# A change to a kernel

A Trainium2 kernel in raw Bass. Each change is traced through the code before it is run; then its result is given, and at the end why.

## The inputs

From the reference program:

~~~python
kernel_name = 'mk_rec_standalone_d1_rec_r8_705aee'
_drawn_inputs = setup_inputs
def setup_inputs(seed: int=0):
    np.random.seed(seed)
    _w = jnp.asarray
    def _rec_inputs():
        import jax
        import jax.numpy as jnp
        _rk = jax.random.key(seed)
        r_input = jax.random.randint(jax.random.fold_in(_rk, 1), (512, 200), 23, 149997, jnp.int32)
        return r_input
    r_input = _rec_inputs()
    def _L0_rec_setup():
        import jax, jax.numpy as jnp
        import numpy as np
        NTOKEN = 18750
        NINP = 64
        NHID = 2 * NINP
        NEDGE = 300000
        B, L = (64, 200)
        def gcn_conv(x, W, b, src, dst, n):
            h = x @ W
            deg = jnp.zeros((n,), h.dtype).at[dst].add(1.0) + 1.0
            dinv = jax.lax.rsqrt(deg)
            norm = dinv[src] * dinv[dst]
            agg = jax.ops.segment_sum(h[src] * norm[:, None], dst, num_segments=n)
            return agg + h * (dinv * dinv)[:, None] + b
        key = jax.random.key(seed)
        ks = jax.random.split(key, 8)
        def xavier(k, shape):
            scale = (2.0 / (shape[0] + shape[1])) ** 0.5
            return scale * jax.random.normal(k, shape, jnp.float32)
        emb = xavier(ks[0], (NTOKEN, NINP)).at[0].set(0.0)
        W1 = xavier(ks[1], (NINP, NHID))
        b1 = jnp.zeros((NHID,), jnp.float32)
        W2 = xavier(ks[2], (NHID, NINP))
        b2 = jnp.zeros((NINP,), jnp.float32)
        edge_index = jax.random.randint(ks[3], (2, NEDGE), 0, NTOKEN, dtype=jnp.int32).astype(jnp.int64)
        inp = jax.random.randint(ks[4], (B, L), 0, NTOKEN, dtype=jnp.int32).astype(jnp.int64)
        input_timestamp = jax.random.randint(ks[5], (B, L), 0, 37500, dtype=jnp.int32).astype(jnp.int64)
        return {'emb': emb, 'W1': W1, 'b1': b1, 'W2': W2, 'b2': b2, 'input': inp, 'input_timestamp': input_timestamp, 'edge_index': edge_index}
    _L0_rec_all = _L0_rec_setup()
    _L0_rec_in = {k: v for k, v in _L0_rec_all.items() if k in ('emb', 'W1', 'b1', 'W2', 'b2', 'input_timestamp', 'edge_index')}
    del _L0_rec_all
    return {'r_input': r_input, 'L0_rec_emb': _L0_rec_in['emb'], 'L0_rec_W1': _L0_rec_in['W1'], 'L0_rec_b1': _L0_rec_in['b1'], 'L0_rec_W2': _L0_rec_in['W2'], 'L0_rec_b2': _L0_rec_in['b2'], 'L0_rec_input_timestamp': _L0_rec_in['input_timestamp'], 'L0_rec_edge_index': _L0_rec_in['edge_index']}
def setup_inputs(seed=0):
    import zlib
    import numpy as np
    out = dict(_drawn_inputs(seed))
    spreads = {'L0_rec_b1': (0.0, 0.1), 'L0_rec_b2': (0.0, 0.1)}
    factors = {'L0_rec_emb': 8.0, 'L0_rec_W1': 8.0}
    for name, (base, spread) in spreads.items():
        noise = np.random.default_rng([zlib.crc32(name.encode()), seed]).standard_normal(out[name].shape)
        drawn = base * np.exp(spread * noise) if base else spread * noise
        out[name] = jnp.asarray(drawn.astype(out[name].dtype))
    for name, factor in factors.items():
        out[name] = (out[name] * factor).astype(out[name].dtype)
    return out
~~~

## The kernel

This version passes the check below. Parts that the changes do not touch are left out, as marked.

~~~python
import struct
from contextlib import ExitStack
import concourse.bass as bass
from concourse import mybir
ALU = mybir.AluOpType
ACT = mybir.ActivationFunctionType
AX = mybir.AxisListType
F32 = mybir.dt.float32
BF16 = mybir.dt.bfloat16
I32 = mybir.dt.int32
I16 = mybir.dt.int16
P = 128
NODES, F, HID, EDGES = 18750, 64, 128, 300000
# ... lines 14 to 23 left out
BLOCKS = -(-NODES // P)
BB = 8
NBATCH = 19
PADB = BB * NBATCH
FULLB = NODES // P
TAIL = NODES - FULLB * P
PARTS = 3
ROW = PARTS * F
ARENA = 260 * ROW
# ... lines 33 to 50 left out
SUP, SPE, WIN = 2, 74, 4
CELLS = 37
ST = SPE * CELLS
# ... lines 54 to 57 left out
PER_CELL = WIN * PER_Q
HALF_U = OU // 2
OT = 2 * SPE
BT = 8
HB = BT // 2
NB = -(-ST // BT)
GT = -(-ST // P)
# ... lines 65 to 68 left out
UR = 8
# ... lines 70 to 72 left out
PT = 2 * BT
# ... lines 74 to 82 left out
ROWTOP = SPE * SUP * P + 255
SLOT = SUP * P
NROWS = BLOCKS * P
# ... lines 86 to 90 left out
def groups_with(column):
    for groups in range(1, SPE):
# ... lines 93 to 95 left out
    return SPE
GROUPS = [groups_with(BOUNDS[q + 1] - 1) for q in range(EG)]
REACH = [min(groups * SLOT, NROWS) for groups in GROUPS]
# ... lines 99 to 101 left out
assert BOUNDS[-1] == USED and BOUNDS[EG] == EARLY_COLS
def gcn_program(nc, r_input, emb, w1, b1, w2, b2, edges, out):
    table = nc.dram_tensor("table", (PADB * P, ROW), BF16, kind="Internal").ap()
# ... lines 105 to 107 left out
    table1 = nc.dram_tensor("table1", (BLOCKS * P, ROW), BF16, kind="Internal").ap()
# ... lines 109 to 111 left out
    with ctx:
        def sb(name, shape, dt):
            return ctx.enter_context(nc.sbuf_tensor(name, shape, dt))
        def sem(name):
            return ctx.enter_context(nc.semaphore(name))
        arena = sb("arena", [P, ARENA], BF16)
        xtab = arena[:, 0:PADB * ROW]
        xtab4 = xtab.rearrange("p (b a f) -> p b a f", a=PARTS, f=F)
        acc = arena[:, PADB * ROW:PADB * ROW + 2 * PADB * F].bitcast(F32)
        acc3 = acc.rearrange("p (b f) -> p b f", f=F)
        raw = xtab.bitcast(I32)
# ... lines 123 to 126 left out
        temp = arena[:, PADB * ROW + 2 * FREE_FROM * F:PADB * ROW + 2 * FULLB * F].bitcast(F32)
# ... lines 128 to 134 left out
        o_rows = flags_at[:, 0:CELLS * PER_CELL]
# ... lines 136 to 139 left out
        qrow = own_at[:, GT * PER_CELL:GT * PER_CELL + 2 * WIN * QROW].rearrange("p (n e) -> p n e", n=2)
        tail = arena[:, PADB * ROW + 2 * PADB * F:ARENA].bitcast(F32)
# ... lines 142 to 159 left out
        oh = sb("oh", [P, max(5 * BLOCKS * HH, DEEP * BT * SUP * P)], BF16)
        grow_t = sb("grow_t", [P, max(4 * P * HH, DEEP * BT * ROW)], BF16)
        steps_oh = [grow_t[:, n * P * HH:(n + 1) * P * HH] for n in range(4)]
        block_oh = [oh[:, n * BLOCKS * HH:(n + 1) * BLOCKS * HH] for n in range(5)]
# ... lines 164 to 167 left out
        more_blocks = raw[:, MORE_AT:MORE_AT + 3 * BLOCKS * HH // 2].bitcast(BF16)
        block_oh += [more_blocks[:, n * BLOCKS * HH:(n + 1) * BLOCKS * HH] for n in range(3)]
        grow = grow_t[:, 0:DEEP * BT * ROW].rearrange("p (s e) -> p s e", s=DEEP)
        dwin = oh[:, 0:DEEP * BT * SUP * P].rearrange("p (s h e t) -> p s h e t", s=DEEP, h=HB, t=TT)
        zring = sb("zring", [P, RING, ROW], BF16)
# ... lines 173 to 188 left out
        ends = sb("ends", [P, GT, WIN], I32)
# ... lines 190 to 195 left out
        begin = sb("begin", [P, GT, WIN], I32)
        within = sb("within", [P, WIN], F32)
# ... lines 198 to 206 left out
        xpart = half[:, 0:UR * SUP * ROW // 2].bitcast(BF16).rearrange("p (n k a f) -> p n k a f", n=UR, k=SUP, a=PARTS)
        xres = res[:, :, :].rearrange("p n f -> p (n f)")[:, 0:UR * SUP * F].rearrange("p (n f) -> p n f", n=UR)
# ... lines 209 to 220 left out
        zero = sb("zero", [P, BLOCKS], BF16)
# ... lines 222 to 251 left out
        py = psum[2:4]
        by_steps, by_lanes = psum[7][:, 0:BLOCKS], psum[7][:, 256:256 + BLOCKS]
# ... lines 254 to 309 left out
        gmm = sem("gmm")
        evac = sem("evac")
# ... lines 312 to 322 left out
        x_tr = sem("x_tr")
        x_ends = sem("x_ends")
        x_oh = sem("x_oh")
        x_mm = sem("x_mm")
        x_chain = sem("x_chain")
        held = sem("held")
        setup_mm = sem("setup_mm")
        w_turned = sem("w_turned")
        w_made = sem("w_made")
        node_tr = sem("node_tr")
        node_zt = sem("node_zt")
        node_mm = sem("node_mm")
        node_x = sem("node_x")
        node_h = sem("node_h")
        rest_mm = sem("rest_mm")
        unit_sum = sem("unit_sum")
        unit_x = sem("unit_x")
        unit_hi = sem("unit_hi")
        unit_res = sem("unit_res")
# ... lines 342 to 348 stand in the diff
        picked = sem("picked")
        deal_ready = sem("deal_ready")
        deal_out = sem("deal_out")
        deal_in = sem("deal_in")
        last_in = sem("last_in")
        fill_ready = sem("fill_ready")
        filled = sem("filled")
        out_idx = sem("out_idx")
        round_done = sem("round_done")
# ... lines 358 to 364 stand in the diff
        CUT = 3 * COLS
        def cut_last():
            what, stride, src, dst, before, wide, cut = steps[-1]
            assert what == "exchange" and stride < COLS
            steps[-1] = (what, stride, src, dst, before, wide, CUT)
            return done + (0 if cut else 2)
        for k in range(1, SB + 1):
            if k == 7:
                steps.append(("sign", k - 1, cur, other, done, ALL, 0))
                done, cur, other = done + 1, other, cur
            for bit in range(k - 1, -1, -1):
                if k < 7:
                    steps.append(("two ways", (1 << bit, 1 << (k - 1 - bit)), cur, other, done, ALL, 0))
                    done, cur, other = done + 4, other, cur
                    continue
                fresh = k >= 8 and bit in (k - 1, 6)
                if fresh:
                    done = cut_last()
                    turns.append((done, cur, CHUNKS))
# ... lines 384 to 418 left out
        for i, what in enumerate(steps):
# ... lines 420 to 422 left out
        TURN_STEP = [i for i, what in enumerate(steps) if what[0] in ("from_l", "from_t", "units")]
# ... lines 424 to 426 left out
        assert TURN_STEP[LAST_TURN + 1] > DEG_AT + 6
# ... lines 428 to 432 left out
        def open_batch(sl):
            return CELLS * sl // BT
        def close_batch(sl):
            return (CELLS * (sl + 1) - 1) // BT
# ... lines 437 to 446 left out
        assert prep_at(EARLY) - 3 > RANKED
# ... lines 448 to 461 left out
        LATE = [sl for sl in range(SPE) if close_batch(sl) - 2 < LISTED]
        FETCHES = [(max(prep_at(g) - 4, 0), "rank", g, 0) for g in range(2, GT)]
        FETCHES += [(max(prep_at(g) - 1, 0), "cell", g, 0) for g in range(1, GT)]
        FETCHES += [(prep_at(g) + 2, "quarter", g, q) for g in range(1, GT) for q in range(1, WIN)]
        FETCHES += [(ROUND_AT + LIST_STEP * (u // 8) - 1, "unit", u, 0) for u in range(OU)]
        FETCHES.sort(key=lambda fetch: fetch[0])
        def planned(layer):
            due = {}
            for sl in range(SPE):
                if layer or sl not in LATE:
                    for part in range(2):
                        due.setdefault(close_batch(sl) - 2 + part, []).append(("o", sl, part))
            late = {}
            if layer == 0:
                for sl in LATE:
                    at = LISTED + 4 + LATE_STEP * LATE.index(sl)
                    late[at] = sl
                    due[at] = due.get(at, []) + [("m", sl, part) for part in range(2)]
            items = [due.get(j, []) for j in range(NB)]
            assert sum(len(now) for now in items) == OT
            return items, late
        PLAN, MINI = zip(*(planned(layer) for layer in range(2)))
        ITEMS = [[item for now in plan for item in now] for plan in PLAN]
        FIRST_ITEM = [[sum(len(now) for now in plan[:j]) for j in range(NB + 1)] for plan in PLAN]
        NI = len(ITEMS[0])
        def first_block(sl):
            return (sl - 1) % SPE * SUP
        def group_of(b):
            return (b // SUP + 1) % SPE
        def units_of(layer):
            late = {sl: at for at, sl in MINI[layer].items()}
            units = [(first_block(sl), min(SUP, BLOCKS - first_block(sl)), late[sl] + 3 if sl in late else close_batch(sl) + 2)
                     for sl in range(SPE)]
            return sorted(((b, n, min(at, NB)) for b, n, at in units), key=lambda unit: unit[2])
        UNITS = [units_of(layer) for layer in range(2)]
        NU = len(UNITS[0])
        LAG = 9
        assert all(b[2] - a[2] > LAG + 1 or b[2] == NB for a, b in zip(UNITS[0], UNITS[0][UR:]))
# ... lines 500 to 506 stand in the diff
            return 16 * (TAB1[n] + sum(len(stores(b, blocks)) for b, blocks, _ in UNITS[1][n:upto:UR]))
        def units_for(q):
            own = [u for u, (b, n, at) in enumerate(UNITS[1]) if b * P < REACH[q]]
            return max(own) + 1
        UPTO = [units_for(q) for q in range(EG)]
        STORED_AT = [UNITS[1][upto - 1][2] + 10 for upto in UPTO]
        FILL_FROM, FILL_STEP, FILLS = 20, 3, RT // FILL
        SCATTER_AT = FILL_FROM + FILL_STEP * FILLS
        TAKEN_AT = [[j for j in range(NB) for _ in PLAN[layer][j]] for layer in range(2)]
        def issued(layer):
            gathers = [(HB * STORED_AT[SET_OF[t]], t) for t in range(EARLY_COLS)] if layer else []
            scatters, fetches = [], [] if layer else list(FETCHES)
            out, i = [], 0
            for slot in range(HB * NB):
                at = slot * STEP[layer]
                half = int(at)
                if at > HB * NB - AHEAD:
                    break
                if i < NI and at >= HB * (TAKEN_AT[layer][i] - LEAD):
                    out.append((half, "rows", i, 0))
                    i += 1
                elif fetches and at >= HB * fetches[0][0]:
                    out.append((half,) + fetches.pop(0)[1:])
                elif gathers and at >= gathers[0][0]:
                    t = gathers.pop(0)[1]
                    out.append((half, "gather", t, 0))
                    if t + 1 in BOUNDS:
                        scatters += [(max(HB * SCATTER_AT, at + 10 * HB), n) for n in COLS_OF[SET_OF[t]]]
                elif scatters and at >= scatters[0][0]:
                    out.append((half, "scatter", scatters.pop(0)[1], 0))
                elif layer and i < NI and (i < RING or HB * (TAKEN_AT[layer][i - RING] + 2) <= at):
                    out.append((half, "rows", i, 0))
                    i += 1
            assert i == NI and not fetches
# ... lines 541 to 545 left out
        def units_at(layer, j):
            return [(u, b, n) for u, (b, n, at) in enumerate(UNITS[layer]) if at == j]
# ... lines 548 to 560 left out
        def bank_plan(layer):
# ... lines 562 to 574 left out
            for j in range(NB):
                for guest in guests_at(layer, j):
                    guest_at[guest] = take(j, guest, j + 4)
                for x in range(HB * j + AHEAD, HB * (j + 1) + AHEAD):
                    if x < HB * NB:
# ... lines 580 to 594 left out
        def _(sp):
# ... lines 596 to 612 left out
            for g in range(NBATCH):
                sp.wait_ge(lo_done, g + 1)
                sp.dma_start(table[g * BB * P:(g + 1) * BB * P, :].rearrange("(b p) f -> p b f", p=P),
                             xtab[:, g * BB * ROW:(g + 1) * BB * ROW].rearrange("p (b f) -> p b f", f=ROW)).then_inc(tab_out, 16)
# ... lines 617 to 627 left out
            def deal_load(lo):
                sp.wait_ge(deal_out, 32)
                n = min(WRAP, DONE8 - lo)
                sp.dma_start(deal[:, lo:lo + n],
                             bass.AP(tensor=dealt.tensor, offset=lo, ap=[[DONE8, P], [DONE8 + 1, n], [1, 1]]),
# ... lines 633 to 636 left out
            def list_load():
                sp.wait_ge(over_out, 16)
                sp.dma_start(o_rows[0:SPE, :], over[0:ST, :].rearrange("(d w) e -> d (w e)", w=CELLS)).then_inc(o_in, 16)
            def unit_out(layer, u, b, n):
                if layer == 0:
                    sp.wait_ge(unit_lo, u + 1)
                    sp.dma_start(table1[b * P:(b + n) * P, :].rearrange("(b p) f -> p b f", p=P),
                                 xpart[:, u % UR, 0:n, :, :].rearrange("p b a f -> p b (a f)")).then_inc(tab1_out[u % UR], 16)
                else:
                    sp.wait_ge(unit_x, NU + u + 1)
                    sp.wait_ge(tab1_out[u % UR], rows_out(u, u % UR))
                    for b1, n1, row in stores(b, n):
                        sp.dma_start(nodes[row:row + n1 * P, :].rearrange("(b p) f -> p b f", p=P),
                                     acc3[:, b1:b1 + n1, :]).then_inc(tab1_out[u % UR], 16)
            rows = out.rearrange("a b f -> (a b) f").rearrange("(p r t) f -> p r (t f)", p=P, t=FILL)
            def fill_part(i):
                if i == 0:
                    sp.wait_ge(tab1_out[LAST_UNIT % UR], rows_out(LAST_UNIT + 1, LAST_UNIT % UR))
                    sp.dma_start(lrow[:, :], nodes[LAST_AT:LAST_AT + 1, :].to_broadcast([P, F])).then_inc(last_in, 16)
                else:
                    sp.wait_ge(fill_ready, 1)
                    sp.dma_start(rows[:, i - 1, :], fill).then_inc(filled, 16)
            def sources_in(layer, p):
                sp.wait_ge(s_ready, layer * NP + max(p - RBUFS + 1, 0) + FREE)
                if layer == 0:
                    sp.wait_ge(rel_out, 16 * (p * PT // P + 1))
# ... lines 663 to 668 stand in the diff
                for p in range(NB):
                    if layer == 0:
                        for name, g in prep_steps(p - 6):
                            if name == "rel":
                                rel_store(g)
                        if p == LIST_AT + 1:
                            list_rows()
                        if p == LIST_AT + 5:
                            list_load()
                        if p == DEAL_AT + 7:
                            deal_store()
                        if p - DEAL_AT - 10 in range(0, 3 * len(DEALS), 3):
                            deal_load(DEALS[(p - DEAL_AT - 10) // 3])
                    for unit in units_at(layer, p - 7 - lag):
                        unit_out(layer, *unit)
                    if p % 2 == 0 and (layer == 0 or p // 2 >= RBUFS):
                        sources_in(layer, p // 2)
# ... lines 686 to 703 stand in the diff
            pool.iota(io_r[:, :], pattern=[[1, RT]], base=0, channel_multiplier=0).then_inc(iotas, 1)
            pool.iota(it_y[:, 0:1], pattern=[[1, 1]], base=0, channel_multiplier=1).then_inc(iotas, 1)
            pool.iota(iorep[:, :, :], pattern=[[1, SUP * P], [0, TT]], base=0, channel_multiplier=0,
                      allow_small_or_imprecise_dtypes=True).then_inc(iotas, 1)
            pool.iota(cell[:, :], pattern=[[P, GT]], base=0, channel_multiplier=1).then_inc(iotas, 1)
            pool.wait_ge(hist_oh, AT_ONCE // 2 + 1)
            pool.iota(sgn_t[:, 6, :], pattern=[[0, P]], base=0, channel_multiplier=0,
                      allow_small_or_imprecise_dtypes=True).then_inc(iotas, 1)
            for k in range(7, SB):
                dst, bits, q = sgn_l[:, k - 7, :], SB - 7, k - 7
                pattern = [[0, 1 << (bits - 2 - q)], [1, 2], [1, 2]] if q < bits - 1 else [[1, 2]]
                if k == 0:
                    pattern[2] = [0, 2]
                if q:
                    pattern = pattern + [[0, 1 << q]]
                pool.iota(dst, pattern=[d for d in pattern if d[1] > 1], base=0, channel_multiplier=0,
                          allow_small_or_imprecise_dtypes=True).then_inc(iotas, 1)
            flat = line.rearrange("t e -> (t e)").rearrange("(n a) -> n a", a=1)
# ... lines 722 to 740 left out
            def unit_keys(u):
                pool.wait_ge(units_ready, u // 8 + 1)
                pool.indirect_dma_start(
                    out=o_keys[0:SPE, u * UNIT:(u + 1) * UNIT], out_offset=None, in_=flat,
                    in_offset=bass.IndirectOffsetOnAxis(ap=o_pos[0:SPE, u:u + 1], axis=0)).then_inc(units_in, 16)
# ... lines 746 to 748 left out
            for q in range(1, WIN):
                quarter_rows(0, q)
            result = out.rearrange("a b f -> (a b) f")
            def early_gather(t):
# ... lines 753 to 755 left out
                if t in BOUNDS:
                    for n in range(UR):
                        pool.wait_ge(tab1_out[n], rows_out(UPTO[SET_OF[t]], n))
# ... lines 759 to 776 left out
            for layer in range(2):
                rows_of = (table, table1)[layer]
                if layer == 0:
                    pool.wait_ge(tab_out, 16 * NBATCH)
                else:
                    for n in range(UR):
                        pool.wait_ge(tab1_out[n], 16 * TAB1[n])
                listed = layer > 0
                for half, what, n, q in ISSUED[layer]:
                    if half:
                        pool.wait_ge(gmm, HB * layer * NB + half)
# ... lines 788 to 799 left out
                    else:
                        if not listed:
                            pool.wait_ge(o_sources, 1)
                            listed = True
                        kind, blk, part = ITEMS[layer][n]
                        col = part * SPE + blk
                        pool.wait_ge(zmm, layer * NI + n + 1)
                        pool.indirect_dma_start(
                            out=zring[:, n % RING, :], out_offset=None, in_=rows_of,
                            in_offset=bass.IndirectOffsetOnAxis(ap=sidx[:, col:col + 1], axis=0)).then_inc(gathered[n % RING], 16)
                if layer:
                    for n in range(UR):
                        pool.wait_ge(tab1_out[n], rows_out(NU, n))
                    for what in (late_gather, scatter):
                        for t in range(EARLY_COLS, USED):
                            what(t)
                    for q in range(QG):
                        pool.wait_ge(put[q], 2 * 16 * len(COLS_OF[q]))
                if layer == 0:
# ... lines 819 to 824 stand in the diff
                        pool.wait_ge(x_idx, t + (layer * ALL + 1))
                        pool.sem_inc(held, 1)
                        pool.indirect_dma_start(
                            out=zring[:, 0, :], out_offset=None, in_=rows_of,
                            in_offset=bass.IndirectOffsetOnAxis(ap=xsrc[:, 0:1], axis=0)).then_inc(x_got[layer], 16)
                    pool.wait_ge(x_sums, layer + 1)
                    if layer == 0:
                        for n in range(UR):
                            pool.wait_ge(tab1_out[n], 16 * TAB1[n])
# ... lines 834 to 840 stand in the diff
                                           acc3[:, b:b + n, :]).then_inc(x_out, 16)
                        pool.wait_ge(x_out, X_ROWS)
                        pool.dma_start(fill.rearrange("p (t f) -> p t f", f=F),
                                       nodes[LAST_AT:LAST_AT + 1, :].unsqueeze(1).to_broadcast([P, FILL, F])).then_inc(x_out, 16)
                        pool.wait_ge(x_out, X_ROWS + 16)
                        pool.dma_start(result.rearrange("(p r t) f -> p r (t f)", p=P, t=FILL),
                                       fill.unsqueeze(1).to_broadcast([P, RT // FILL, FILL * F])).then_inc(x_out, 16)
                        pool.wait_ge(x_out, X_ROWS + 32)
                        pool.sem_inc(round_done, 1)
                        with pool.Fori(0, RCOLS // ROUND) as r:
                            pool.wait_ge(out_idx, r + 1)
                            pool.sem_inc(held, 1)
                            for t in range(ROUND):
                                pool.indirect_dma_start(
                                    out=acc[:, t * F:(t + 1) * F], out_offset=None, in_=nodes,
                                    in_offset=bass.IndirectOffsetOnAxis(ap=oidx[:, 0, t:t + 1], axis=0)).then_inc(gathered[t // OG], 16)
                            for q in range(QG):
                                pool.wait_ge(gathered[q], (r + 1) * (16 * OG) + 16 * ring_used(2, q))
                                pool.sem_inc(held, 1)
# ... lines 860 to 869 left out
                pool.sem_inc(redone, 1)
        @block.scalar
        def _(act):
# ... lines 873 to 883 left out
            def lanes(lo, up):
                for s, n in enumerate(LANES_BY_ACT):
                    if lo <= n < up:
# ... lines 887 to 961 left out
            for layer in range(2):
                for j in range(NB + LAG):
                    if j < NB:
                        act.wait_ge(ymm, layer * NB + j + 1 - DEEP + FREE)
                        for h in range(HB):
                            act.wait_ge(gmm, HB * layer * NB + HB * j + h + 1)
                            act.activation(grow[:, (layer * NB + j) % DEEP, h * 2 * ROW:(h + 1) * 2 * ROW],
                                           psum[HALF_BANK[layer][HB * j + h][0]][:, 0:2 * ROW],
# ... lines 970 to 976 left out
                    if layer == 0:
                        for u, b, n in units_at(0, j - 3):
                            act.wait_ge(unit_x, u + 1)
                            if u >= UR:
                                act.wait_ge(tab1_out[u % UR], 16 * (u // UR))
                            act.activation(xpart[:, u % UR, 0:n, 0, :], acc3[:, b:b + n, :], ACT.Copy).then_inc(unit_hi, 1)
                        for u, b, n in units_at(0, j - 5):
                            act.wait_ge(unit_res, u + 1)
                            act.activation(xpart[:, u % UR, 0:n, 1, :], b3(xres[:, u % UR, 0:n * F]), ACT.Copy).then_inc(unit_mid, 1)
        @block.tensor
        def _(pe):
# ... lines 988 to 1018 left out
            def degrees():
                pe.wait_ge(deg_steps, 1)
                pe.matmul(psum[5][:, 0:BLOCKS], diff[:, :], stepsum[:, 0:BLOCKS], start=True, stop=True).then_inc(setup_mm, 1)
# ... lines 1022 to 1057 left out
            for n, (ready, src, units) in enumerate(turns):
# ... lines 1059 to 1076 left out
                if n == LAST_TURN:
                    assert n + 1 == NBATCH
# ... lines 1079 to 1095 left out
            def bank_free(what, n):
                if what == "half" and n >= 0:
                    pe.wait_ge(evac, HB * layer * NB + n + 1 + FREE)
                if what == "turn":
                    pe.wait_ge(targets_ready, n + 1)
                if what == "mini":
                    pe.wait_ge(mini_out, n + 1)
                if what == "over":
                    pe.wait_ge(o_sources, 1)
                if what == "flag":
                    pe.wait_ge(flag_ready, 1)
            turn_cells(0)
            many = None
            for layer in range(2):
                tab_seen = [0]
                def table_to(blk):
                    while layer and tab_seen[0] < len(PIECES) and blk >= (PIECES[tab_seen[0] - 1][1] if tab_seen[0] else 0):
                        pe.wait_ge(tab_in[tab_seen[0]], 16)
                        tab_seen[0] += 1
                out_of = {}
                for i, item in enumerate(ITEMS[layer]):
                    out_of[item] = i % OHRING
                place = {item: i for i, item in enumerate(ITEMS[layer])}
                def gather(j, t):
                    c = j * BT + t
                    w = c % CELLS
                    table_to(min(w * WIN + WIN, BLOCKS) - 1)
                    bank = psum[HALF_BANK[layer][HB * j + t // 2][0]]
                    for q in range(WIN):
                        mm = pe.matmul(bank[q * ROOM:(q + 1) * ROOM, t % 2 * ROW:(t % 2 + 1) * ROW],
                                       s_oh[:, j // 2 % SBUFS, (j % 2 * BT + t) * P + q * ROOM:(j % 2 * BT + t) * P + (q + 1) * ROOM],
                                       xtab[:, (w * WIN + q) * ROW:(w * WIN + q + 1) * ROW], start=True, stop=True)
                    if t % 2:
                        mm.then_inc(gmm, 1)
                def sums(sl, k):
                    return py[sl % 2][:, k * ROW:(k + 1) * ROW]
                def own_rows(sl):
                    b = first_block(sl)
                    table_to(min(b + SUP, BLOCKS) - 1)
                    pe.matmul(py[sl % 2][:, 0:SUP * ROW], ident_h[:, :], xtab[:, b * ROW:(b + SUP) * ROW], start=True, stop=False)
                def rows_in(item):
                    i = place[item]
                    pe.wait_ge(gathered[i % RING], 16 * (i // RING + 1 + ring_used(layer, i % RING)))
                    return i % RING
                def surplus(j):
                    mini = []
                    for item in PLAN[layer][j]:
                        kind, blk, n = item
# ... lines 1144 to 1151 left out
                    if mini:
                        bank, before = GUEST_BANK[layer][("mini", LATE.index(MINI[layer][j]))]
                        bank_free(*before)
                        pt = psum[bank]
                        ring = [rows_in(item) for item in mini]
                        for k in range(SUP):
                            for n, u in enumerate(ring):
                                mm = pe.matmul(pt[:, k * ROW:(k + 1) * ROW], ooh[:, out_of[mini[n]], k * P:(k + 1) * P], zring[:, u, :],
                                               start=(n == 0), stop=(n == 1))
                                if k == SUP - 1:
                                    mm.then_inc(zmm, 1)
                def scatter(j, t):
                    c = j * BT + t
                    if c >= ST:
                        return
                    sl, w = c // CELLS, c % CELLS
                    if w == 0:
                        own_rows(sl)
                    for k in range(SUP):
                        mm = pe.matmul(sums(sl, k), dwin[:, (layer * NB + j) % DEEP, t // TT, k * P:(k + 1) * P, t % TT],
                                       grow[:, (layer * NB + j) % DEEP, t * ROW:(t + 1) * ROW],
# ... lines 1173 to 1178 stand in the diff
                    if x and x % (2 * HB) == 0:
                        pe.wait_ge(s_ready, layer * NP + FREE + x // (2 * HB) + 1)
                    for t in (x % HB * 2, x % HB * 2 + 1):
                        gather(x // HB, t)
                for x in range(AHEAD):
                    gather_half(x)
                for j in range(NB):
                    pe.wait_ge(d_ready, layer * NB + j + 1)
                    if layer == 0:
                        for name, g in prep_steps(j):
                            if name == "rel":
                                turn_cells(g)
                        if j == OVER_AT:
                            pe.wait_ge(o_ready, 1)
                            pe.wait_ge(targets_ready, GT)
                            bank, before = GUEST_BANK[0][("over", 0)]
                            bank_free(*before)
                            for h in range(2):
                                mm = pe.transpose(psum[bank][:, h * SPE:(h + 1) * SPE], o_keys[0:SPE, h * P:(h + 1) * P], ident[0:SPE, 0:SPE])
# ... lines 1198 to 1205 left out
                    for x in range(HB * j + AHEAD, HB * j + AHEAD + HB):
                        if x < HB * NB:
                            gather_half(x)
                    for h in range(HB):
                        pe.wait_ge(evac, HB * layer * NB + HB * j + h + 1 + FREE)
# ... lines 1211 to 1239 left out
        def _(dve):
# ... lines 1241 to 1256 left out
            def one_hots(n):
                if n >= BLOCK_BUFS:
                    dve.wait_ge(hist_mm, n - BLOCK_BUFS + 1)
                compared(block_oh[n % BLOCK_BUFS], dhi, BLOCKS, n).then_inc(hist_oh, 1)
# ... lines 1261 to 1291 left out
            link(dve.tensor_scalar(group[:, :], group[:, :], float(SPE + 1), None, ALU.min))
            link(dve.scalar_tensor_tensor(out=cell_f[:, :], in0=group[:, :], scalar=-float(CELLS), in1=cc, op0=ALU.mult, op1=ALU.add))
            link(dve.tensor_scalar(bound[:, :], cell_f[:, :], float(WIN), 256.0, ALU.mult, ALU.add))
# ... lines 1295 to 1297 left out
            for q in range(WIN):
# ... lines 1299 to 1319 left out
            link(dve.tensor_scalar(key_b.bitcast(F32), key_a, float(SPE - 1), -float(SPE), ALU.is_equal, ALU.mult))
# ... lines 1321 to 1334 left out
            def deg_step(i):
                if i == 0:
                    dve.wait_ge(counted, 1)
                    link(dve.tensor_copy(stepsum[:, 0:BLOCKS], by_steps))
                    dve.sem_inc(deg_steps, 1)
                    note(dve.tensor_scalar(deg[:, 0:BLOCKS], by_lanes, 1.0, None, ALU.add))
                    link(dve.tensor_scalar(minus_h, ident[:, :], -1.0, None, ALU.mult))
                if i == 2:
                    dve.wait_ge(setup_mm, 4)
                    link(dve.scalar_tensor_tensor(out=deg[:, 0:BLOCKS], in0=psum[5][:, 0:BLOCKS], scalar=0.5, in1=deg[:, 0:BLOCKS],
# ... lines 1345 to 1347 left out
                if i == 4:
# ... lines 1349 to 1354 left out
                    note(dve.memset(dinv[:, BLOCKS:PADB], 0.0))
                    link(dve.tensor_scalar(dinv[:, FULLB:BLOCKS], rowf[:, :], float(TAIL), dinv[:, FULLB:BLOCKS], ALU.is_lt, ALU.mult))
# ... lines 1357 to 1385 left out
            def exchange(src, dst, stride, lo, up):
                a, b = (x[:, lo:up].rearrange("p (g t s) -> p g t s", t=2, s=stride) for x in (src, dst))
# ... lines 1388 to 1390 left out
            for i, (what, k, src, dst, before, wide, cut) in enumerate(steps):
# ... lines 1392 to 1408 left out
                elif what == "exchange":
                    for lo, up in ((0, cut), (cut, wide)) if cut else ((0, wide),):
                        if came:
                            came(lo // COLS, up // COLS)
                        exchange(src, dst, k, lo, up)
# ... lines 1414 to 1439 left out
            assert n_turn == LAST_TURN + EARLY_ROUNDS
# ... lines 1441 to 1468 left out
            def quarters(g):
                dve.wait_ge(cell_in[g % 2], 16 * (g // 2 + 1))
                for q in range(WIN - 1):
                    link(dve.tensor_scalar(beyond[:, 0:SEEN], qrow[:, g % 2, 0:SEEN], ends_f[:, WIN * g + q:WIN * g + q + 1], 0.0,
                                           ALU.is_lt, ALU.add, accum_out=within[:, q:q + 1]))
                note(dve.tensor_scalar(bad[:, g:g + 1], qrow[:, g % 2, SEEN - 1:SEEN], ends_f[:, WIN * g + WIN - 2:WIN * g + WIN - 1], None,
                                       ALU.is_lt))
                link(dve.tensor_tensor(begin[:, g, 1:WIN], within[:, 0:WIN - 1], begin[:, g, 0:1].to_broadcast([P, WIN - 1]), ALU.add))
                dve.sem_inc(quarter_ready, 1)
            def sources(g):
                rows = qrow[:, g % 2, :].rearrange("p (q e) -> p q e", e=QROW)
                end = ends_f[:, WIN * g:WIN * (g + 1)].unsqueeze(2)
                src4, after4 = (x.rearrange("p (q e) -> p q e", q=WIN) for x in (src_of, beyond[:, 0:P]))
                on4, at4 = (x.rearrange("p (q e) -> p q e", q=WIN) for x in (unit_on, unit_at))
                lead4 = rows[:, :, ROOM:QROW].rearrange("p q (u e) -> p q u e", e=UNIT)[:, :, :, 0]
                dve.wait_ge(quarter_in[g % 2], 16 * (WIN - 1) * (g // 2 + 1))
# ... lines 1485 to 1487 left out
                note(dve.tensor_copy(turn_row[:, g % 2, :].rearrange("p (q e) -> p q e", q=WIN), rows[:, :, 0:ROOM]))
                note(dve.tensor_scalar(src4, rows[:, :, 0:ROOM].bitcast(I32), 9, P - 1, ALU.logical_shift_right, ALU.bitwise_and))
                note(dve.tensor_tensor(after4, rows[:, :, 0:ROOM], end.to_broadcast([P, WIN, ROOM]), ALU.is_ge))
                note(dve.tensor_tensor(on4, lead4, end.to_broadcast([P, WIN, PER_Q]), ALU.is_lt))
                note(dve.tensor_tensor(at4, begin[:, g, :].unsqueeze(2).to_broadcast([P, WIN, PER_Q]),
                                       unit_off[:, :].unsqueeze(1).to_broadcast([P, WIN, PER_Q]), ALU.add))
                link(dve.tensor_tensor(bad[:, GT + WIN * g:GT + WIN * (g + 1)], rows[:, :, QROW - 1], ends_f[:, WIN * g:WIN * (g + 1)], ALU.is_lt))
# ... lines 1495 to 1544 left out
            def unit_round(n):
                of = o_list[0:SPE, n * 8:(n + 1) * 8]
                if n == 0:
                    dve.wait_ge(o_in, 16)
                link(dve.max(of, o_rows[0:SPE, :]))
                note(dve.tensor_copy(o_pos[0:SPE, n * 8:(n + 1) * 8], of))
                link(dve.match_replace(o_rows[0:SPE, :], of, o_rows[0:SPE, :], 0.0))
                dve.sem_inc(units_ready, 1)
                if n == ROUNDS - 1:
                    link(dve.max(top8[0:SPE, :], o_rows[0:SPE, :]))
                    link(dve.tensor_scalar(bad[0:SPE, BAD_LIST:BAD_LIST + 1], top8[0:SPE, 0:1], 0.0, None, ALU.is_gt))
            def unit_masks():
                keys_of = o_keys[0:SPE, :]
                of4 = keys_of.rearrange("p (u e) -> p u e", e=UNIT)
                ids, same = o_rows[0:SPE, 0:OU * UNIT].bitcast(I32), o_rows[0:SPE, OU * UNIT:2 * OU * UNIT]
                ids4, same4 = (x.rearrange("p (u e) -> p u e", e=UNIT) for x in (ids, same))
                live = o_rows[0:SPE, 2 * OU * UNIT:2 * OU * UNIT + OU]
                dve.wait_ge(units_in, 16 * OU)
                link(dve.tensor_scalar(ids, keys_of.bitcast(I32), 16, None, ALU.logical_shift_right))
                note(dve.tensor_scalar(live, o_list[0:SPE, :], 0.0, None, ALU.is_gt))
                link(dve.tensor_tensor(same4, ids4, ids4[:, :, 0:1].to_broadcast([SPE, OU, UNIT]), ALU.is_equal))
                link(dve.tensor_tensor(same4, same4, live.unsqueeze(2).to_broadcast([SPE, OU, UNIT]), ALU.mult))
# ... lines 1567 to 1612 left out
            assert PICK_AT > LIST_AT + 2 and FLAG_AT + 20 < NB
            dve.wait_ge(w_made, 3)
            for layer in range(2):
                def s_build(p):
                    dve.wait_ge(srow_in[p % RBUFS], 16 * (layer * len(range(p % RBUFS, NP, RBUFS)) + p // RBUFS + 1))
                    if p >= SBUFS:
                        dve.wait_ge(gmm, HB * layer * NB + 2 * HB * (p - SBUFS + 1))
                    dve.tensor_scalar(s_oh[:, p % SBUFS, :], srow[:, p % RBUFS, :], rowf[:, 0:1], None, ALU.is_equal).then_inc(s_ready, 1)
                def y_out(sl):
                    b = first_block(sl)
                    dve.tensor_reduce(acc3[:, b:b + SUP, :],
                                      py[sl % 2][:, 0:SUP * ROW].rearrange("p (k a f) -> p k f a", a=PARTS, f=F), AX.X,
                                      ALU.add).then_inc(y_evac, 1)
                def late_out(sl):
                    pt = psum[GUEST_BANK[0][("mini", LATE.index(sl))][0]]
                    b = first_block(sl)
                    dve.wait_ge(zmm, RING + max(i for i, item in enumerate(ITEMS[0]) if item[:2] == ("m", sl)) + 1)
                    link(dve.tensor_reduce(tmp[:, :, :], pt[:, 0:SUP * ROW].rearrange("p (k a f) -> p k f a", a=PARTS, f=F), AX.X, ALU.add))
                    dve.wait_ge(y_evac, sl + 1)
                    rows = acc3[:, b:b + SUP, :]
                    dve.tensor_tensor(rows, rows, tmp[:, :, :], ALU.add).then_inc(mini_out, 1)
                def taken_out(j0, j1):
                    for sl in range(SPE):
                        if j0 <= close_batch(sl) < j1:
                            y_out(sl)
# ... lines 1638 to 1640 left out
                def units_step(j):
                    for u, b, n in units_at(layer, j - 1):
                        sl = group_of(b)
                        if layer == 0 and sl in LATE:
                            dve.wait_ge(mini_out, LATE.index(sl) + 1)
                        else:
                            dve.wait_ge(y_evac, layer * SPE + sl + 1)
# ... lines 1648 to 1658 left out
                    for u, b, n in units_at(layer, j - 4):
                        dve.wait_ge(unit_hi, u + 1)
                        if u >= UR:
                            dve.wait_ge(unit_mid, u - UR + 1)
                            dve.wait_ge(unit_lo, u - UR + 1)
                        dve.tensor_tensor(b3(xres[:, u % UR, 0:n * F]), acc3[:, b:b + n, :], xpart[:, u % UR, 0:n, 0, :],
                                          ALU.subtract).then_inc(unit_res, 1)
                    for u, b, n in units_at(layer, j - 6):
                        dve.wait_ge(unit_mid, u + 1)
                        dve.wait_ge(unit_res, u + 1)
                        dve.tensor_tensor(xpart[:, u % UR, 0:n, 2, :], b3(xres[:, u % UR, 0:n * F]), xpart[:, u % UR, 0:n, 1, :],
                                          ALU.subtract).then_inc(unit_lo, 1)
                out_of = {}
                for i, item in enumerate(ITEMS[layer]):
                    out_of[item] = i % OHRING
                def item_one_hot(item):
                    kind, blk, n = item
                    col = n * SPE + blk
# ... lines 1677 to 1680 left out
                for j in range(NB):
# ... lines 1682 to 1685 left out
                    made = [P, (min((j + 1) * BT, ST) - j * BT) // TT, SUP * P, TT]
                    dve.tensor_tensor(dwin[:, (layer * NB + j) % DEEP, 0:made[1], :, :], iorep[:, :, :].unsqueeze(1).to_broadcast(made),
                                      dl_h[:, j * BT:j * BT + TT * made[1]].rearrange("p (h t) -> p h t", t=TT).unsqueeze(2)
                                      .to_broadcast(made), ALU.is_equal).then_inc(d_ready, 1)
                    units_step(j)
                    if layer == 0:
                        prepare(j)
                    if j % 2 == 0 and j // 2 + 1 < NP:
                        s_build(j // 2 + 1)
                dve.wait_ge(ymm, (layer + 1) * NB + FREE)
                taken_out(NB - DEEP, NB)
                for j in range(NB, NB + LAG):
                    units_step(j)
                if layer == 0:
                    many = dve.value_load(flag[0:1, 0:1], min_val=0, max_val=1)
                with dve.If(many >= 1):
                    def then(ins):
                        chain.add()
                        ins.then_inc(x_chain, 1)
                        dve.wait_ge(x_chain, chain.value())
                    made_x = [layer * 8 * CHUNKS]
                    def prepared(ins):
                        made_x[0] += 1
# ... lines 1709 to 1714 stand in the diff
                            dve.wait_ge(srow_in[p], 16 * (len(range(p, NP, RBUFS)) + 1))
                    else:
                        for n in range(UR):
                            dve.wait_ge(tab1_out[n], rows_out(NU, n))
                        for q in range(QG):
                            dve.wait_ge(put[q], 2 * 16 * len(COLS_OF[q]))
                    then(dve.tensor_tensor(acc3, xtab4[:, :, 0, :], xtab4[:, :, 1, :], ALU.add))
                    then(dve.tensor_tensor(acc3, acc3, xtab4[:, :, 2, :], ALU.add))
                    dve.sem_inc(x_begin, 1)
                    for c in range(CHUNKS):
                        dve.wait_ge(x_turn, layer * CHUNKS + c + 1)
                        dve.sem_inc(held, 1)
                        key = k_a[:, c * COLS:(c + 1) * COLS].bitcast(I32)
                        to = k_b[:, c * COLS:(c + 1) * COLS]
                        t0, t1, t2 = (half[:, q * COLS:(q + 1) * COLS].bitcast(I32) for q in range(3))
                        prepared(dve.tensor_copy(key.bitcast(F32), psum[c][:, :]))
                        prepared(dve.tensor_scalar(t0, key, 24, None, ALU.logical_shift_right))
                        prepared(dve.tensor_scalar(t1.bitcast(F32), t0, 1.0, float(SPE), ALU.is_equal, ALU.mult))
# ... lines 1733 to 1815 left out
~~~

## The check

Each version is built for the chip and then run in the instruction-level simulator with its race detector on. The run must end, and the outputs must be finite and agree with the reference within bounds. A version can fail by a data race, a semaphore race, a deadlock, NaN or inf, wrong values, a read of memory that it has not written, or a refusal by the build. The simulator fills memory that was never written with NaN and refuses most reads of bytes that still belong to an earlier tile.

## Change 1, to the kernel above

~~~diff
--- before.py
+++ after.py
@@ -342,7 +342,8 @@
         unit_mid = sem("unit_mid")
         unit_lo = sem("unit_lo")
         tab1_out = [sem(f"tab1_out{n}") for n in range(UR)]
-        tab_in = [sem(f"tab_in{n}") for n in range(4)]
+        tab_in = [sem(f"tab_in{n}") for n in range(8)]
+        x_base = sem("x_base")
         x_sums = sem("x_sums")
         x_out = sem("x_out")
         redone = sem("redone")
@@ -358,7 +359,7 @@
         put = [sem(f"put{q}") for q in range(QG)]
         block = ctx.enter_context(nc.Block())
         FREE = 2
-        PIECES = [(0, 37), (37, 74), (74, 110), (110, BLOCKS)]
+        PIECES = [(0, 20), (20, 40), (40, 60), (60, 80), (80, 100), (100, 116), (116, 132), (132, BLOCKS)]
         steps = []
         turns = []
         done, cur, other = 0, k_b, k_a
@@ -500,7 +501,7 @@
         def stores(b, n):
             return [(b, n, b * P)]
         NODE_ROWS = [part for b, n, _ in UNITS[1] for part in stores(b, n)]
-        X_ROWS = 64 + 16 * len(NODE_ROWS)
+        X_ROWS = 16 * len(PIECES) + 16 * len(NODE_ROWS)
         TAB1 = [(NU - n + UR - 1) // UR for n in range(UR)]
         LAST_UNIT = [u for u, (b, n, at) in enumerate(UNITS[1]) if b == FULLB][0]
         def rows_out(upto, n):
@@ -663,6 +664,18 @@
                 sp.dma_start(srow[:, p % RBUFS, :],
                              srel[p * PT:(p + 1) * PT, :].rearrange("t e -> (t e)").rearrange("(a x) -> a x", a=1)
                              .to_broadcast([P, PT * P])).then_inc(srow_in[p % RBUFS], 16)
+            def last_gather(n):
+                return (SPE - 1) * CELLS + (PIECES[n][1] - 1) // WIN
+            def piece_in(n):
+                lo, up = PIECES[n]
+                sp.wait_ge(gmm, last_gather(n) // 2 + 1)
+                for slot in range(UR):
+                    own = [u for u in range(slot, NU, UR) if UNITS[0][u][0] < up]
+                    if own:
+                        sp.wait_ge(tab1_out[slot], 16 * (own[-1] // UR + 1))
+                sp.dma_start(xtab[:, lo * ROW:up * ROW].rearrange("p (b f) -> p b f", f=ROW),
+                             table1[lo * P:up * P, :].rearrange("(b p) f -> p b f", p=P)).then_inc(tab_in[n], 16)
+            assert all(first_block(sl) >= PIECES[-1][0] for sl in range(SPE) if CELLS * sl // BT >= (SPE - 1) * CELLS // BT - 2)
             rel_store(0)
             for layer in range(2):
                 lag = LAG if layer == 0 else 4
@@ -686,18 +699,17 @@
                     if layer and p >= FILL_FROM and (p - FILL_FROM) % FILL_STEP == 0 and (p - FILL_FROM) // FILL_STEP <= FILLS:
                         fill_part((p - FILL_FROM) // FILL_STEP)
                 for j in range(NB - 7, NB + lag + 1):
+                    if layer == 0:
+                        for n in range(len(PIECES) - 1):
+                            if last_gather(n) // (HB * 2) + 1 == j:
+                                piece_in(n)
                     for unit in units_at(layer, j - lag):
                         unit_out(layer, *unit)
                 if layer == 0:
                     for p in range(RBUFS):
                         sources_in(1, p)
-                    for n in range(UR):
-                        sp.wait_ge(tab1_out[n], 16 * TAB1[n])
                     sp.wait_ge(ymm, NB + FREE)
-                    sp.wait_ge(redone, 1)
-                    for n, (lo, up) in enumerate(PIECES):
-                        sp.dma_start(xtab[:, lo * ROW:up * ROW].rearrange("p (b f) -> p b f", f=ROW),
-                                     table1[lo * P:up * P, :].rearrange("(b p) f -> p b f", p=P)).then_inc(tab_in[n], 16)
+                    piece_in(len(PIECES) - 1)
             sp.wait_ge(filled, 16 * FILLS)
         @block.gpsimd
         def _(pool):
@@ -819,6 +831,11 @@
                     pool.wait_ge(flag_ready, 1)
                     many = pool.value_load(flag[0:1, 0:1], min_val=0, max_val=1)
                 with pool.If(many >= 1):
+                    if layer == 0:
+                        for n, (lo, up) in enumerate(PIECES):
+                            pool.wait_ge(tab_in[n], 16)
+                            pool.dma_start(xtab[:, lo * ROW:up * ROW].rearrange("p (b f) -> p b f", f=ROW),
+                                           table[lo * P:up * P, :].rearrange("(b p) f -> p b f", p=P)).then_inc(x_base, 16)
                     pool.wait_ge(x_begin, layer + 1)
                     pool.dma_start(k_a.rearrange("p (q e) -> p q e", e=P), line.rearrange("(q p) e -> p q e", p=P)).then_inc(x_keys, 16)
                     with pool.Fori(0, ALL) as t:
@@ -834,7 +851,7 @@
                         for lo, up in PIECES:
                             pool.dma_start(table1[lo * P:up * P, :].rearrange("(b p) f -> p b f", p=P),
                                            xtab[:, lo * ROW:up * ROW].rearrange("p (b f) -> p b f", f=ROW)).then_inc(x_out, 16)
-                        pool.wait_ge(x_out, 64)
+                        pool.wait_ge(x_out, 16 * len(PIECES))
                     else:
                         for b, n, rows in NODE_ROWS:
                             pool.dma_start(nodes[rows:rows + n * P, :].rearrange("(b p) f -> p b f", p=P),
@@ -1173,6 +1190,8 @@
                                        start=False, stop=(w == CELLS - 1 and k == SUP - 1))
                     if t == BT - 1 or c == ST - 1:
                         mm.then_inc(ymm, 1)
+                if layer:
+                    pe.wait_ge(redone, 1)
                 pe.wait_ge(s_ready, layer * NP + FREE + 1)
                 def gather_half(x):
                     bank_free(*HALF_BANK[layer][x][1])
@@ -1709,6 +1728,7 @@
                         ins.then_inc(x_prep, 1)
                         dve.wait_ge(x_prep, made_x[0])
                     if layer == 0:
+                        dve.wait_ge(x_base, 16 * len(PIECES))
                         for n in range(UR):
                             dve.wait_ge(tab1_out[n], 16 * TAB1[n])
                         for p in range(RBUFS):
~~~

### Trace

1. The hunks in order.
   - `tab_in` grows from 4 to 8 semaphores, and `x_base` is new.
   - `PIECES` goes from 4 to 8 block ranges.
   - `X_ROWS` uses 16*len(PIECES).
   - SP gets `last_gather`, `piece_in` and an assert. `piece_in` waits `gmm` and `tab1_out`, then DMAs `table1` into `xtab`.
   - The SP tail loop calls `piece_in` for pieces 0..6. The waits on all of `tab1_out` and on `redone` go, and piece 7 is loaded after `ymm`.
   - The Pool `If` branch in layer 0 waits `tab_in` and reloads `xtab` from `table`, on `x_base`.
   - The Pool wait of 64 becomes 16*len(PIECES).
   - PE waits `redone` before layer 1.
   - DVE waits `x_base` in its branch.

2. Constants. NODES=18750 gives BLOCKS=147. SPE=74 and CELLS=37 give ST=2738. BT=8, HB=4 and NB=ceil(2738/8)=343. So the batches cover columns 0..2743, six more than ST. Halves run 0..1371.

3. Piece bounds against windows. The boundaries 20, 40, 60, 80, 100, 116 and 132 are all multiples of WIN=4, so no window straddles two pieces. Piece 0: (20-1)//4=4, so `last_gather(0)`=73*37+4=2705. Half 2705//2=1352, hence wait `gmm`>=1353. Each half increments `gmm` once, by `if t % 2: mm.then_inc(gmm, 1)`, and column c is in half c//2, so this count names the matmul of column 2705. Piece 3: 79//4=19, column 2720, `gmm` 1361. Piece 6: 131//4=32, column 2733, `gmm` 1367. Piece 7: 146//4=36, column 2737, `gmm` 1369. Matmuls complete in program order according to the Trainium skill (TensorE), so the count covers all earlier gathers.

4. Are the pieces issued at all? The condition is `last_gather(n) // (HB * 2) + 1 == j`, with j from 336 to 352. Pieces 0 and 1 (columns 2705 and 2710) give 339. Piece 6 gives 2733//8+1=342. Each of the seven matches exactly once, and piece 7 comes after the loop.

5. Does `own_rows` still read replaced blocks in layer 0? It reads `xtab` at first_block(sl)..+2. Group 73 starts in batch 2701//8=337 and reads 144..145, in piece 7, whose load sits behind `sp.wait_ge(ymm, NB + FREE)`. Group 72 starts in batch 333 and reads block 142, also in piece 7. Group 66 reads 130..131 in batch 2442//8=305, long before `gmm` 1367 if the gathers lead by only AHEAD halves. AHEAD's value is left out, but the assert covers two batches of lead. Group 0 reads 146..147 at the start. These readers are clear.

6. Does any other layer 0 gather read low blocks after column 2705? In the last sweep, columns 2706..2737 have w=5..36. The loop does not stop there. `for x in range(HB * j + AHEAD, ...)` with `if x < HB * NB` reaches x=1371, and `gather_half(x)` calls `gather(x // HB, t)` for both t. `scatter` has `if c >= ST: return`; `gather` has no such line. Its body starts `c = j * BT + t`, `w = c % CELLS` and goes straight to the four matmuls.

7. By hand for the padding: c=2738 gives w=0, reading blocks 0..3. c=2739 gives w=1, blocks 4..7. c=2742 gives w=4, blocks 16..19. c=2743 gives w=5, blocks 20..23. These are halves 1369, 1370 and 1371. The `rhs` operand is `xtab[:, (w * WIN + q) * ROW:...]`, so PE reads blocks 0..23 of `xtab` once more in layer 0, after the matmul that piece 0's wait names.

8. Does anything order those reads against the DMA of piece 0, which writes `xtab` blocks 0..19? SP releases that DMA after `gmm`>=1353, at least sixteen halves before half 1369. Its other waits are on `tab1_out` for units with block below 20. Groups 1..10 close far earlier, and any late ones have their own early places, so these do not cover half 1369. Before piece 0 SP has also passed `unit_out` for units at batches up to 329, whose `unit_lo` belongs to the DVE steps around 335. None of these needs half 1369. In the other direction, PE in layer 0 waits no `tab_in`: `table_to` is guarded by `while layer and ...`. `redone` is waited only at the top of layer 1. So neither read-after-write nor write-after-read is ordered.

9. Piece 1 (blocks 20..39) waits `gmm`>=2710//2+1=1356, while column 2743 reads blocks 20..23 in half 1371: a second instance. The old code loaded `xtab` only behind `ymm` at NB+FREE and `redone`. The latter comes from Pool after its layer 0 work, and `flag_ready`'s source is left out. The new code has moved the low pieces before the padding, so this exposure is new.

10. Is the result of the padding used? ScalarE copies those PSUM halves to `grow`, but `scatter` returns for c>=ST, so output values are not touched. Both the old and the new rows are finite. The consequence is the unordered access itself, not a wrong number.

11. Can the timing hide it? Piece 0 is 20*192*2 bytes per partition on 128 partitions, about 983 KB, several microseconds by the skill's DMA fit. PE reaches half 1369 about four batches later. Overlap is plausible, and no semaphore separates the two on any schedule.

12. `tab1_out` waits: own[-1]//UR+1 counts the stores of that slot up to that unit. ScalarE waits the earlier store in the slot before it refills `xpart`, so stores of one slot do not overlap and the count is exact. Piece 6 needs groups up to 66, at (37*67-1)//8+2=311; SP has issued these by p=327. No deadlock.

13. `redone`: Pool increments it after the `If`, with no need of layer 1 PE work. In the branch Pool waits all `tab_in`, piece 7 included, and SP's piece 7 does not wait `redone`. The reload from `table` is then finished through `x_base` before DVE adds up `xtab4`. `x_out` totals 128 for eight pieces, matching the new count. These close.

14. Weighing. The padding columns 2738..2743 re-read blocks 0..23 while pieces 0 and 1 may be written, with no ordering in either direction. This happens in the ordinary path, near the end of layer 0. Nothing else found precedes it. The forecast is a data race on `xtab` between SP's DMA and TensorE's moving-operand reads.

Verdict before the run: it fails with a data race (chance of passing: 7 in 100).

### Result

The version failed with a data race.

~~~text
RaceCondition: Single-core race (core 0)
READ(arena) without proper synchronization with prior op WRITE(arena) that updates tab_in0 to 16, but this READ only waited on tab_in0 >= 0. The prior op is SDMA packets on HWDGE queue of SP (qSPDynamicHW) engines 0,1,2,3,4,5,6,7,8,9,10,11,12,13,14,15 (#301 on engine 0).
Prior Instruction I-844 :  SP DMACopy wait:S[tab1_out7]>=32 out=[dt.bfloat16@arena_set:[[49920, 128], [192, 20], [1, 192]]] in=[dt.bfloat16@table1_set:[[192, 128], [24576, 20], [1, 192]]] queue=qSPDynamicHW mode=Copy oob_is_err=True cce_op=AluOpType.bypass single_packet=False ant_dge_precooked=True  update:S[tab_in0]+=16
Current Instruction I-39430 :  PE Matmult wait:S[evac]>=1366 out=[dt.float32@ps5_set:[[512, 32], [1, 192]]] in=[dt.bfloat16@arena_set:[[49920, 128], [1, 192]], dt.bfloat16@keys_set+256:[[10240, 128], [1, 32]]] start_tensor_calc=True stop_tensor_calc=True tile_size=(128, 32) tile_position=(0, 0) 
~~~

## Trying a fix

Steps 7 and 8 found it: `keys_set+256` and arena offset 0 identify column 2738's read of block 0, ordered only by `evac` 1366. The `tab_in0` load wrote those blocks. Padding columns need a window loaded after `ymm`; the last real one, 36, in piece 7, also cures step 9.

~~~diff
--- before.py
+++ after.py
@@ -1136,5 +1136,5 @@
                 def gather(j, t):
                     c = j * BT + t
-                    w = c % CELLS
+                    w = min(c, ST - 1) % CELLS
                     table_to(min(w * WIN + WIN, BLOCKS) - 1)
                     bank = psum[HALF_BANK[layer][HB * j + t // 2][0]]
~~~

Columns 2738 to 2743 now read blocks 144 to 147, as column 2737 does; piece 7 waits `ymm` before replacing 144 to 146, and no piece writes 147. Matmul and `gmm` counts stay, and `scatter` still drops the padding. In layer 1, `table_to` has already seen every piece. The main risk is a second race hidden behind the first, in the early `table1` loads or the moved `redone` wait; none shows in the printed lines. Chance of passing: 86 in 100.

The patched version passed the check.

The pass confirms that the clamp closes the fault; the patched version was not run on a chip. The patch cures it, since no padding read touches blocks 0 to 23, and it gives up none of the seven loads, pieces 0 to 6, that change 1 moved ahead of the `ymm` wait. The second place, piece 1 against column 2743, is covered by the same line. That `keys_set+256` identifies column 2738 rests on `SBUFS` and the place of `s_oh`, both left out.

## Why change 1 failed

The rule is the check's race detector: an SBUF read by TensorE and a write to the same bytes by a DMA that SP issues need a semaphore between them.

Before the change every load into `xtab` from `table1` stood behind `sp.wait_ge(ymm, NB + FREE)`, which covers the padding gathers: PE issues them before the last scatter that increments `ymm`. The call of `scatter` is left out; its place is taken from the `evac` waits that follow `gather_half` in the loop over `j`.

By the printed code a chip's output would be unharmed, because the padding columns of `grow` are never used; not run on a chip.

The trace in hindsight. The forecast was right. Steps 6 to 8 decided it and hold: no bound in `gather`, column 2738 reading blocks 0..3, and piece 0 released at `gmm` 1353.

Recounted: last gathers 2705, 2710, 2720, 2733 and 2737; waits 1353, 1356, 1361, 1367 and 1369; piece 0 is 983,040 bytes; 1369 - 1352 = 17 halves.

Step 5 leaned on `AHEAD` and step 8 on the places of late units, both left out; the patched version's pass reports no fault there.

To carry over. When a load over a table is moved from a wait on the end of a loop to a wait on the last useful read, run the reading loop to its real end. Padding iterations whose index wraps by a modulo may read the replaced bytes again, even if their results are thrown away.
